# A change to a kernel

A Trainium2 kernel in raw Bass. Each change is traced through the code before it is run; then its result is given, and at the end why.

## The inputs

The reference program's inputs, by name, type and shape:

~~~text
x: float32 [12500, 64]
src: int32 [212500]
dst: int32 [212500]
edge_attr_64: float32 [212500, 64]
L0_gnn_W: float32 [64, 128]
L0_gnn_attn_l: float32 [2, 64]
L0_gnn_attn_r: float32 [2, 64]
L0_gnn_bn_gamma: float32 [64]
L0_gnn_bn_beta: float32 [64]
L1_gnn_W1: float32 [64, 64]
L1_gnn_a1s: float32 [64]
L1_gnn_a1d: float32 [64]
L1_gnn_b1: float32 [64]
L1_gnn_W2: float32 [64, 64]
L1_gnn_a2s: float32 [64]
L1_gnn_a2d: float32 [64]
L1_gnn_b2: float32 [64]
L1_gnn_W3: float32 [64, 64]
L1_gnn_a3s: float32 [64]
L1_gnn_a3d: float32 [64]
L1_gnn_b3: float32 [64]
~~~

## The kernel

This version passes the check below. Parts that the changes do not touch are left out, as marked.

~~~python
from contextlib import ExitStack
import concourse.bass as bass
from concourse import mybir
F32 = mybir.dt.float32
I32 = mybir.dt.int32
BF16 = mybir.dt.bfloat16
ALU = mybir.AluOpType
ACT = mybir.ActivationFunctionType
AX = mybir.AxisListType
P = 128
D = 64
NB = 125
Q = 18
CAP = P * Q
GROUP = 4
BANK = 512
CHUNKS = -(-Q // GROUP)
SLOPE = 0.2
EPS = 1e-5
BIG = float(2 ** 80)
ROW = D + 2
def bcast(ap, axis, count):
    wide = ap.unsqueeze(axis)
    shape = list(wide.shape)
    shape[axis] = count
    return wide.to_broadcast(shape)
def chunk_cols(g):
    return range(g * GROUP, min((g + 1) * GROUP, Q))
class Constants:
    def __init__(self, nc, ctx):
        def sb(name, shape, dt=F32):
            return ctx.enter_context(nc.sbuf_tensor(name, shape, dt))
        self.ident = sb("ident", [P, P])
        self.ones = sb("ones", [P, P])
        self.iota_nodes = sb("iota_nodes", [P, NB])
        self.eps = sb("eps", [P, 1])
        self.last_unit = sb("last_unit", [1, 1], I32)
        self.nc = nc
        self.taken = []
    def sem(self, name):
        self.taken.append(self.nc.alloc_semaphore(name=name))
        return self.taken[-1]
    def end_phase(self):
        self.nc.clear_and_free_semaphores(self.taken)
        self.nc.all_engine_barrier()
        self.taken = []
def wait_apart(eng, sem, value, passed):
    eng.wait_ge(sem, value)
    eng.sem_inc(passed, 1)
def own_steps(eng, chain, base=0):
    count = {}
    def step(ins, signal=None):
        signal, before = (chain, base) if signal is None else (signal, 0)
        count[id(signal)] = count.get(id(signal), 0) + 1
        ins.then_inc(signal, 1)
        eng.wait_ge(signal, before + count[id(signal)])
    step.taken = lambda: count[id(chain)]
    return step
def list_units(nc, con, dst, unit_ints, unit_floats, n_nodes, n_edges):
# ... lines 60 to 65 left out
    with ExitStack() as ctx:
        def sb(name, shape, dt=F32):
            return ctx.enter_context(nc.sbuf_tensor(name, shape, dt))
        def ps(name):
            return ctx.enter_context(nc.psum_tensor(name, [P, BANK], F32))
# ... lines 71 to 113 left out
        MADE = 13
        with nc.Block() as block:
            @block.sync
            def _(sp):
                def rows_of(off):
                    return dst[off:off + n_edges].rearrange("(p j) -> p j", p=rows)
                sp.dma_start(dst_rows[:, :], rows_of(0)).then_inc(dst_loaded, 16)
                sp.dma_start(dst_next[:, :], rows_of(1)).then_inc(dst_loaded, 16)
                sp.wait_ge(list_made, 4)
                sp.dma_start(unit_ints.rearrange("(p c) k -> p c k", p=P), ints[:, :, :]).then_inc(stored, 16)
                sp.dma_start(unit_floats.rearrange("(p c) k -> p c k", p=P), floats[:, :, :]).then_inc(stored, 16)
                sp.wait_ge(stored, 32)
            @block.gpsimd
            def _(gp):
                def iota(out, pattern, base=0, channel=0):
                    gp.iota(out, pattern, base=base, channel_multiplier=channel,
                            allow_small_or_imprecise_dtypes=True).then_inc(const_made, 1)
                def where(out, compare, fill, base, n, column=-1):
                    gp.affine_select(out=out, in_=out, compare_op=compare, fill=fill, base=base,
                                     pattern=[[column, n]], channel_multiplier=-column
                                     ).then_inc(const_made, 1)
# ... lines 135 to 219 left out
def layer_norm_relu(e, step, con, x, out, square, small, nb, to_act, from_act):
    mean, var, rstd = small
    step(e.tensor_reduce(mean, x, AX.X, ALU.add))
    step(e.tensor_scalar(mean, mean, 1.0 / D, None, ALU.mult))
    step(e.tensor_tensor(out, x, bcast(mean, 2, D), ALU.subtract), to_act)
    e.wait_ge(from_act, 1)
    step(e.tensor_reduce(var, square, AX.X, ALU.add), to_act)
    e.wait_ge(from_act, 2)
    step(e.reciprocal(rstd, rstd))
    step(e.tensor_tensor(out, out, bcast(rstd, 2, D), ALU.mult), to_act)
def layer_norm_act(ac, con, out, final, square, small, to_act, from_act, seen):
    mean, var, rstd = small
    ac.wait_ge(to_act, seen + 1)
    ac.activation(square, out, ACT.Square).then_inc(from_act, 1)
    ac.wait_ge(to_act, seen + 2)
    ac.activation(rstd, var, ACT.Sqrt, bias=con.eps[0:NB, 0:1], scale=1.0 / D).then_inc(from_act, 1)
    ac.wait_ge(to_act, seen + 3)
    ac.activation(final, out, ACT.Relu).then_inc(from_act, 1)
# ... lines 238 to 273 left out
def first_nodes(nc, con, x, attn_l, attn_r, w, table, heads, n_nodes):
    nb = n_nodes // NB
    with ExitStack() as ctx:
        def sb(name, shape, dt=F32):
            return ctx.enter_context(nc.sbuf_tensor(name, shape, dt))
        def ps(name):
            return ctx.enter_context(nc.psum_tensor(name, [P, BANK], F32))
# ... lines 281 to 296 left out
            def _(sp):
                sp.dma_start(xs[:, :, :], x.rearrange("(p b) d -> p b d", p=NB)).then_inc(loaded, 16)
                sp.dma_start(ws[:, :], w).then_inc(w_loaded, 16)
                for k, a in enumerate((attn_l, attn_r)):
                    sp.dma_start(wp[:, k, :], a.rearrange("h d -> (h d)").partition_broadcast(D)
                                 ).then_inc(w_loaded, 16)
                sp.wait_ge(products_copied, groups)
                sp.dma_start(table.rearrange("(p b) d -> p b d", p=NB), rows_out[:, :, :]).then_inc(stored, 16)
                sp.wait_ge(stored, 16)
            @block.vector
            def _(ve):
                step = own_steps(ve, chain)
                ve.wait_ge(w_loaded, 48)
                step(ve.tensor_tensor(wp[:, :, :], wp[:, :, :], bcast(ws[:, :], 1, 2), ALU.mult))
                step(ve.tensor_reduce(wa[:, :], wp[:, :, :].rearrange("p k (h d) -> p (k h) d", h=heads), AX.X,
                                      ALU.add), wa_made)
                ve.wait_ge(loaded, 16)
                layer_norm_relu(ve, step, con, xs[:, :, :], hs[:, :, :], sq[:, :, :], small, nb, to_act, from_act)
            @block.scalar
            def _(ac):
                layer_norm_act(ac, con, hs[:, :, :], rows_out[:, :, 0:D], sq[:, :, :], small, to_act, from_act, 0)
                node_products_copy(ac, ps_t, ps_o, h_t, rows_out[:, :, D:], 2 * heads, nb, turned, turned_copied,
                                   multiplied, products_copied)
            @block.tensor
            def _(te):
                te.wait_ge(wa_made, 1)
                node_products_pe(te, con, rows_out, ps_t, ps_o, h_t, wa[:, :], 2 * heads, nb, from_act, 3, turned,
                                 turned_copied, multiplied, products_copied)
def extend_weights(nc, sb, name, w, a_src, a_dst):
    return sb(name + "_wx", [D, ROW]), sb(name + "_as", [D, D]), sb(name + "_ad", [D, D]), sb(name + "_wp", [D, D])
def load_extended(sp, ext, w, a_src, a_dst, loaded):
    wx, a_s, a_d, _ = ext
    sp.dma_start(wx[:, 0:D], w).then_inc(loaded, 16)
    sp.dma_start(a_s[:, :], a_src.partition_broadcast(D)).then_inc(loaded, 16)
    sp.dma_start(a_d[:, :], a_dst.partition_broadcast(D)).then_inc(loaded, 16)
def make_extended(ve, step, ext):
    wx, a_s, a_d, wp = ext
    for k, a in enumerate((a_s, a_d)):
        step(ve.tensor_tensor(wp[:, :], wx[:, 0:D], a[:, :], ALU.mult))
        step(ve.tensor_reduce(wx[:, D + k:D + k + 1], wp[:, :], AX.X, ALU.add))
def middle_nodes(nc, con, x, h0, gamma, beta, w, a_src, a_dst, x_mid, table, n_nodes):
    nb = n_nodes // NB
    with ExitStack() as ctx:
        def sb(name, shape, dt=F32):
            return ctx.enter_context(nc.sbuf_tensor(name, shape, dt))
        def ps(name):
            return ctx.enter_context(nc.psum_tensor(name, [P, BANK], F32))
# ... lines 344 to 361 left out
        def by_feature(t):
            return t[:, :, :].rearrange("p b d -> p d b")
        with nc.Block() as block:
            @block.sync
            def _(sp):
                sp.dma_start(hs[:, :, :], h0.rearrange("(p b) d -> p b d", p=NB)).then_inc(loaded, 16)
                sp.dma_start(xs[:, :, :], x.rearrange("(p b) d -> p b d", p=NB)).then_inc(loaded, 16)
                sp.dma_start(gm[:, :], gamma.partition_broadcast(NB)).then_inc(loaded, 16)
                sp.dma_start(bt[:, :], beta.partition_broadcast(NB)).then_inc(loaded, 16)
                load_extended(sp, ext, w, a_src, a_dst, w_loaded)
                sp.wait_ge(mid_made, 1)
                sp.dma_start(x_mid.rearrange("(p b) d -> p b d", p=NB), xs[:, :, :]).then_inc(stored, 16)
                sp.wait_ge(products_copied, groups)
                sp.dma_start(table.rearrange("(p b) d -> p b d", p=NB), rows_out[:, :, :]).then_inc(stored, 16)
                sp.wait_ge(stored, 32)
# ... lines 377 to 396 left out
            def _(ac):
                ac.wait_ge(centred, 1)
                ac.activation(sq[:, :, :], hs[:, :, :], ACT.Square).then_inc(squared, 1)
                ac.wait_ge(summed, 2)
                ac.activation(root[:, :], ps_stat[0:NB, 0:D], ACT.Sqrt, bias=con.eps[0:NB, 0:1],
                              scale=1.0 / n_nodes).then_inc(rooted, 1)
                layer_norm_act(ac, con, hs[:, :, :], hs[:, :, :], sq[:, :, :], small, to_act, from_act, 0)
                node_products_copy(ac, ps_t, ps_o, h_t, rows_out, ROW, nb, turned, turned_copied,
                                   multiplied, products_copied)
            @block.tensor
            def _(te):
                for k in range(2):
                    te.wait_ge(part_made, k + 1)
                    te.matmul(ps_stat[0:NB, 0:D], con.ones[0:NB, 0:NB], part[:, :]).then_inc(summed, 1)
                te.wait_ge(w_made, 4)
                node_products_pe(te, con, hs, ps_t, ps_o, h_t, ext[0][:, :], ROW, nb, from_act, 3, turned,
                                 turned_copied, multiplied, products_copied)
def attention_layer(nc, con, name, units, src, dst, table, out, edge_attr=None, attn_l=None, w_out=None,
                    bias=None, residual=None, next_weights=None):
    unit_ints, unit_floats = units
    first = edge_attr is not None
    heads = 2 if first else 1
    row = D + 2 * heads
    part = D + 1
    vals = 2 * heads
    out_cols = D if (first or residual is not None) else ROW
    OUT_LAG = 3 if residual is None else 2
    PARTS = 3
    SCORE_AT = BANK // 2
    PROJ_AT = P
    MAX_AT = BANK // 2
    with ExitStack() as ctx:
        def sb(tag, shape, dt=F32):
            return ctx.enter_context(nc.sbuf_tensor(f"{name}_{tag}", shape, dt))
        def ps(tag):
            return ctx.enter_context(nc.psum_tensor(f"{name}_{tag}", [P, BANK], F32))
        def sem(tag):
            return con.sem(f"{name}_{tag}")
        def two(make, tag, *args):
            return [make(f"{tag}{k}", *args) for k in range(2)]
# ... lines 437 to 465 left out
        result_t = sb("result_t", [heads * D, NB])
        if first:
            edges = two(sb, "edges", [P, Q, D])
            pairs_t = sb("pairs_t", [P, Q // 2, P])
# ... lines 470 to 480 left out
            if residual is not None:
                res_sb = two(sb, "res_sb", [NB, D])
            else:
                ext = extend_weights(nc, sb, "ext", *next_weights)
        ps_big = [ps(f"ps_big{g}") for g in range(CHUNKS)]
        ps_edge, ps_acc, ps_out = ps("ps_edge"), ps("ps_acc"), ps("ps_out")
        int_loaded, idx_loaded, meta_loaded, own_loaded, gathered, stored, edges_loaded, res_loaded = (
            two(sem, tag) for tag in ("int_loaded", "idx_loaded", "meta_loaded", "own_loaded",
                                      "gathered", "stored", "edges_loaded", "res_loaded"))
        rows_taken = two(sem, "rows_taken")
        store_int_loaded, w_loaded, w_made, state_set = (
            sem("store_int_loaded"), sem("w_loaded"), sem("w_made"), sem("state_set"))
        chain = sem("chain")
        passed_sp, passed_gp, passed_te = sem("passed_sp"), sem("passed_gp"), sem("passed_te")
        local_made, onehot_built, turned, onehot_copied, mask_made = (
            sem("local_made"), sem("onehot_built"), sem("turned"), sem("onehot_copied"), sem("mask_made"))
        pairs_turned, pairs_copied, scored, scores_copied, scores_ready = (
            sem("pairs_turned"), sem("pairs_copied"), sem("scored"), sem("scores_copied"), sem("scores_ready"))
        masked_made, columns_maxed, maxima_turned = (
            sem("masked_made"), sem("columns_maxed"), sem("maxima_turned"))
        split_made, expanded, logits_made, weights_made = (
            sem("split_made"), sem("expanded"), sem("logits_made"), sem("weights_made"))
        rows_weighted, aggregated = sem("rows_weighted"), sem("aggregated")
        result_made, result_turned, result_copied, projected, out_made = (
            sem("result_made"), sem("result_turned"), sem("result_copied"), sem("projected"), sem("out_made"))
        def last_pair(eng):
            last = eng.value_load(con.last_unit[0:1, 0:1], min_val=0, max_val=unit_ints.shape[0] - 3)
            return eng.snap(last // 2)
        def unit_pairs(eng):
            return eng.snap(last_pair(eng) + 1)
        with nc.Block() as block:
            @block.sync
            def _(sp):
                last = last_pair(sp)
                pairs = sp.snap(last + 1)
                def node0_of(ints):
                    return sp.value_load(ints[0:1, 0:1], min_val=0, max_val=table.shape[0] - NB)
                def window(array, edge0):
                    return array[bass.ds(edge0, CAP)].rearrange("(p t) -> p t", p=P)
                def wait_used(sem, value, wait):
                    if wait:
                        wait_apart(sp, sem, value, passed_sp)
                def load_unit(u, h, k, wait):
                    sp.dma_start(unit_int[h][:, :], unit_ints[bass.ds(u, 1), :]).then_inc(int_loaded[h], 16)
                    wait_apart(sp, int_loaded[h], 16 * k + 16, passed_sp)
                    node0 = node0_of(unit_int[h])
                    edge0 = sp.value_load(unit_int[h][0:1, 1:2], min_val=0, max_val=src.shape[0] - CAP)
                    wait_used(gathered[h], 16 * Q * k, wait)
                    sp.dma_start(idx[h][:, :], window(src, edge0)).then_inc(idx_loaded[h], 16)
                    wait_used(onehot_built, 2 * k + h - 1, wait)
                    sp.dma_start(dst_ids[h][:, :], window(dst, edge0)).then_inc(meta_loaded[h], 16)
                    wait_used(rows_weighted, 2 * k + h - 1, wait)
                    sp.dma_start(unit_par[h][:, :], unit_floats[bass.ds(u, 1), :].to_broadcast([P, 4])
                                 ).then_inc(meta_loaded[h], 16)
                    if first:
                        sp.dma_start(edges[h][:, :, :], edge_attr[bass.ds(edge0, CAP), :]
                                     .rearrange("(p t) d -> p t d", p=P)).then_inc(edges_loaded[h], 16)
                    sp.dma_start(own[h][:, :], table[bass.ds(node0, NB), :]).then_inc(own_loaded[h], 16)
                def load_residual(n, h):
                    if residual is not None:
                        node0 = node0_of(unit_int[h])
                        if not (isinstance(n, int) and n == 0):
                            wait_apart(sp, out_made, n, passed_sp)
                        sp.dma_start(res_sb[h][:, :], residual[bass.ds(node0, NB), :]
                                     ).then_inc(res_loaded[h], 16)
                def store(u, h, k):
                    sp.dma_start(store_int[:, :], unit_ints[bass.ds(u, 1), :]).then_inc(store_int_loaded, 16)
                    wait_apart(sp, store_int_loaded, 16 * u + 16, passed_sp)
                    node0 = node0_of(store_int)
                    wait_apart(sp, stored[1 - h], 16 * k + 32 + 16 * h, passed_sp)
                    wait_apart(sp, out_made, u + OUT_LAG, passed_sp)
                    sp.dma_start(out[bass.ds(node0, NB), :], out_sb[h][:, :]).then_inc(stored[h], 16)
                if first:
                    for half in range(2):
                        sp.dma_start(w_cols[half * D:(half + 1) * D, :], w_out).then_inc(w_loaded, 16)
                        sp.dma_start(w_heads[half * D:(half + 1) * D, :], w_out[:, half * D:(half + 1) * D]
                                     ).then_inc(w_loaded, 16)
                    sp.dma_start(al[:, :], attn_l.rearrange("h d -> (h d)").partition_broadcast(P)
                                 ).then_inc(w_loaded, 16)
                else:
                    sp.dma_start(bias_sb[:, :], bias.partition_broadcast(NB)).then_inc(w_loaded, 16)
                    if next_weights:
                        load_extended(sp, ext, *next_weights, w_loaded)
                for h in range(2):
                    sp.sem_inc(stored[h], 32)
                sp.sem_inc(res_loaded[1], 16)
                load_unit(0, 0, 0, False)
                load_unit(1, 1, 0, False)
                for h in range(2):
                    load_residual(h, h)
                    load_unit(2 + h, h, 1, True)
                with sp.Fori(0, last) as i:
                    for h in range(2):
                        n = sp.snap(2 * i + 2 + h)
                        load_residual(n, h)
                        load_unit(n + 2, h, i + 2, True)
                        store(sp.snap(2 * i + h), h, i)
                for h in range(2):
                    store(sp.snap(2 * last + h), h, last)
                for h in range(2):
                    wait_apart(sp, idx_loaded[h], 16 * pairs + 16, passed_sp)
                    wait_apart(sp, meta_loaded[h], 32 * pairs + 32, passed_sp)
                    wait_apart(sp, own_loaded[h], 16 * pairs + 16, passed_sp)
                    if first:
                        wait_apart(sp, edges_loaded[h], 16 * pairs + 16, passed_sp)
                    wait_apart(sp, stored[h], 16 * pairs + 32, passed_sp)
            @block.gpsimd
            def _(gp):
                pairs = unit_pairs(gp)
                with gp.Fori(0, pairs) as i:
                    for h in range(2):
                        gp.wait_ge(rows_taken[h], i + 1)
                        wait_apart(gp, idx_loaded[h], 16 * i + 16, passed_gp)
                        for t in range(Q):
                            gp.indirect_dma_start(rows_in[h][:, t, :], None, table[:, :],
                                                  bass.IndirectOffsetOnAxis(ap=idx[h][:, t:t + 1], axis=0)
                                                  ).then_inc(gathered[h], 16)
            @block.vector
            def _(ve):
                pairs = unit_pairs(ve)
                STEPS = 20 if first else 23
                ve.wait_ge(w_loaded, 5 * 16 if first else 4 * 16 if next_weights else 16)
                if first:
                    step = own_steps(ve, w_made)
                    step(ve.tensor_tensor(al[:, :], al[:, :], w_cols[:, :], ALU.mult))
                    step(ve.tensor_reduce(wl[:, :], al[:, :].rearrange("p (h d) -> p h d", h=heads), AX.X,
                                          ALU.add))
                    step(ve.memset(pair_w[:, :], 0.0))
                    step(ve.tensor_copy(pair_w[0:D, 0:heads], wl[0:D, :]))
                    step(ve.tensor_copy(pair_w[D:P, heads:2 * heads], wl[D:P, :]))
                elif next_weights:
                    make_extended(ve, own_steps(ve, w_made), ext)
                step = own_steps(ve, state_set)
                step(ve.memset(acc[:, :], 0.0))
                step(ve.memset(rescale[1][:, :], 0.0))
                step(ve.memset(max_state[:, :], 0.0))
                step(ve.memset(ps_acc[0:NB, 0:heads * part], 0.0))
                if residual is not None:
                    step(ve.memset(res_sb[1][:, :], 0.0))
                step(ve.memset(ps_out[:, :], 0.0))
                ve.sem_inc(result_turned, 1)
                def build_onehot(n, k, h):
                    ve.wait_ge(meta_loaded[h], 32 * k + 32)
                    ve.tensor_scalar(dst_local[:, :], dst_ids[h][:, :], unit_par[h][:, 0:1], None,
                                     ALU.subtract).then_inc(local_made, 1)
                    ve.wait_ge(local_made, n + 1)
                    ve.tensor_tensor(onehot[h][:, :, :], bcast(con.iota_nodes[:, :], 1, Q),
                                     bcast(dst_local[:, :], 2, NB), ALU.is_equal).then_inc(onehot_built, 1)
                def finish(i, h, n, step):
                    ve.wait_ge(weights_made, 2 * n + 2)
                    for hd in range(heads):
                        span = slice(hd * part, (hd + 1) * part)
                        step(ve.scalar_tensor_tensor(acc[:, span], acc[:, span], rescale[1 - h][:, hd:hd + 1],
                                                     ps_acc[0:NB, span], ALU.mult, ALU.add))
                    step(ve.tensor_scalar(inverse[:, :], acc[:, D::part], 1e-16, None, ALU.add))
                    step(ve.reciprocal(inverse[:, :], inverse[:, :]))
                    if first:
                        step(ve.tensor_scalar(result[:, 0:D], acc[:, 0:D], inverse[:, 0:1], None, ALU.mult))
                        ve.tensor_scalar(result[:, D:2 * D], acc[:, part:part + D], inverse[:, 1:2], None,
                                         ALU.mult).then_inc(result_made, 1)
                        return
                    ve.scalar_tensor_tensor(result[:, :], acc[:, 0:D], inverse[:, 0:1], bias_sb[:, :],
                                            ALU.mult, ALU.add).then_inc(result_made, 1)
                    if residual is not None:
                        ve.wait_ge(result_made, n + 1)
                        ve.wait_ge(res_loaded[1 - h], 16 * i + 16)
                        ve.wait_ge(stored[1 - h], 16 * i + 16 + 16 * h)
                        ve.tensor_tensor(out_sb[1 - h][:, :], result[:, :], res_sb[1 - h][:, :], ALU.add
                                         ).then_inc(out_made, 1)
                def begin(h, step):
                    carries, begins, low = (unit_par[h][0:NB, k:k + 1] for k in (1, 2, 3))
                    step(ve.tensor_copy(node_vals[:, 0:heads], own[h][:, D + heads:row]))
                    if first:
                        step(ve.tensor_scalar(max_before[:, :], max_state[:, :], carries, low, ALU.mult, ALU.add))
                        return
                    step(ve.tensor_tensor(self_max[:, :], own[h][:, D:D + 1], own[h][:, D + 1:D + 2], ALU.add))
                    step(ve.scalar_tensor_tensor(self_max[:, :], self_max[:, :], SLOPE, self_max[:, :],
                                                 ALU.mult, ALU.max))
                    step(ve.tensor_scalar(self_max[:, :], self_max[:, :], begins, None, ALU.mult))
                    step(ve.scalar_tensor_tensor(max_before[:, :], max_state[:, :], carries, self_max[:, :],
                                                 ALU.mult, ALU.add))
                def begin_sums(h, step):
                    carries, begins = (unit_par[h][0:NB, k:k + 1] for k in (1, 2))
                    ve.tensor_scalar(self_row[:, 0:D], own[h][:, 0:D], begins, None, ALU.mult)
                    step(ve.tensor_copy(self_row[:, D:part], begins))
                    step(ve.scalar_tensor_tensor(acc[:, :], acc[:, :], carries, self_row[:, :],
                                                 ALU.mult, ALU.add))
                def weigh(i, h, n, k_next, step):
                    ve.wait_ge(gathered[h], 16 * Q * i + 16 * Q)
                    ve.wait_ge(own_loaded[h], 16 * i + 16)
                    if first:
                        ve.wait_ge(scores_copied, n + 1)
                        ve.wait_ge(edges_loaded[h], 16 * i + 16)
                        ve.tensor_tensor(scores_sum[:, :, :], edge_scores[:, :, :], rows_in[h][:, :, D:D + heads],
                                         ALU.add).then_inc(scores_ready, 1)
                        ve.tensor_tensor(edges[h][:, :, :], edges[h][:, :, :], rows_in[h][:, :, 0:D], ALU.add
                                         ).then_inc(rows_taken[h], 1)
                    begin(h, step)
                    ve.wait_ge(aggregated, n + 1)
                    build_onehot(n + 1, k_next, 1 - h)
                    finish(i, h, n, step)
                    if not first:
                        begin_sums(h, step)
                    for hd in range(heads):
                        ve.wait_ge(masked_made, heads * n + hd + 1)
                        ve.tensor_reduce(column_max[:, hd, :], masked[:, hd, :, :].rearrange("p t n -> p n t"),
                                         AX.X, ALU.max).then_inc(columns_maxed, 1)
                    ve.wait_ge(maxima_turned, n + 1)
                    step(ve.tensor_reduce(max_src[:, :], ps_acc[0:NB, MAX_AT:MAX_AT + heads * P]
                                          .rearrange("p (h e) -> p h e", h=heads), AX.X, ALU.max))
                    step(ve.tensor_tensor(max_unit[:, :], node_vals[:, 0:heads], max_src[:, :], ALU.add))
                    step(ve.scalar_tensor_tensor(max_unit[:, :], max_unit[:, :], SLOPE, max_unit[:, :],
                                                 ALU.mult, ALU.max))
                    step(ve.tensor_tensor(node_vals[:, heads:vals], max_before[:, :], max_unit[:, :], ALU.max))
                    step(ve.tensor_copy(node_split[:, 0, :], node_vals[:, :]))
                    step(ve.tensor_tensor(rest[:, :], node_vals[:, :], node_split[:, 0, :], ALU.subtract))
                    step(ve.tensor_copy(node_split[:, 1, :], rest[:, :]))
                    ve.tensor_tensor(node_split[:, 2, :], rest[:, :], node_split[:, 1, :], ALU.subtract
                                     ).then_inc(split_made, 1)
                    step(ve.tensor_tensor(rescale[h][:, :], max_before[:, :], node_vals[:, heads:vals],
                                          ALU.subtract))
                    step(ve.tensor_copy(max_state[:, :], node_vals[:, heads:vals]))
                    ve.wait_ge(expanded, n + 1)
                    step(ve.tensor_reduce(edge_vals[:, :, :], ps_edge[:, 0:Q * PARTS * vals]
                                          .rearrange("p (t s k) -> p t k s", s=PARTS, k=vals), AX.X, ALU.add))
                    scores = scores_sum[:, :, :] if first else rows_in[h][:, :, D:D + 1]
                    step(ve.tensor_tensor(logits[:, :, :], scores, edge_vals[:, :, 0:heads], ALU.add))
                    step(ve.scalar_tensor_tensor(logits[:, :, :], logits[:, :, :], SLOPE, logits[:, :, :],
                                                 ALU.mult, ALU.max))
                    step(ve.tensor_tensor(logits[:, :, :], logits[:, :, :], edge_vals[:, :, heads:vals],
                                          ALU.subtract))
                    ve.tensor_scalar(logits[:, :, :], logits[:, :, :], 0.0, None, ALU.min).then_inc(logits_made, 1)
                    ve.wait_ge(weights_made, 2 * n + 3)
                    rows = edges[h] if first else rows_in[h]
                    for hd in range(heads):
                        ins = ve.tensor_tensor(weighted[:, :, hd * part:hd * part + D], rows[:, :, 0:D],
                                               bcast(weights[:, :, hd], 2, D), ALU.mult)
                    if not first:
                        ins.then_inc(rows_taken[h], 1)
                    ve.tensor_copy(weighted[:, :, D::part], weights[:, :, :]).then_inc(rows_weighted, 1)
                for h in range(2):
                    ve.sem_inc(rows_taken[h], 1)
                build_onehot(0, 0, 0)
                with ve.Fori(0, pairs) as i:
                    for h in range(2):
                        n = ve.snap(2 * i + h)
                        step = own_steps(ve, chain, ve.snap(n * STEPS))
                        weigh(i, h, n, i + h, step)
                        assert step.taken() == STEPS, step.taken()
                n = ve.snap(2 * pairs)
                ve.wait_ge(aggregated, n + 1)
                finish(pairs, 0, n, own_steps(ve, chain, ve.snap(n * STEPS)))
            @block.scalar
            def _(ac):
                pairs = unit_pairs(ac)
                def copy_pairs(n):
                    ac.wait_ge(pairs_turned, n + 1)
                    for j0 in range(0, Q // 2, GROUP):
                        j1 = min(j0 + GROUP, Q // 2)
                        ins = ac.activation(
                            pairs_t[:, j0:j1, :],
                            ps_big[j0 // GROUP][:, 0:(j1 - j0) * P].rearrange("p (j e) -> p j e", e=P),
                            ACT.Copy)
                    ins.then_inc(pairs_copied, 1)
                def copy_scores(n):
                    ac.wait_ge(scored, n + 1)
                    ac.activation(edge_scores[:, :, :], ps_out[:, SCORE_AT:SCORE_AT + Q * heads]
                                  .rearrange("p (t k) -> p t k", k=heads), ACT.Copy
                                  ).then_inc(scores_copied, 1)
                def make_mask(n, h):
                    ac.wait_ge(onehot_built, n + 1)
                    ac.activation(mask[:, :, :], onehot[h][:, :, :], ACT.Copy, bias=-BIG, scale=BIG
                                  ).then_inc(mask_made, 1)
                def copy_result(n):
                    if residual is None:
                        ac.wait_ge(result_turned, n + 1)
                        ac.activation(result_t[:, :], ps_out[0:heads * D, 0:NB], ACT.Copy if first else ACT.Relu
                                      ).then_inc(result_copied, 1)
                def copy_out(i, h, n):
                    if residual is None:
                        ac.wait_ge(projected, n + 1)
                        ac.wait_ge(stored[h], 16 * i + 16)
                        ac.activation(out_sb[h][:, :], ps_out[0:NB, PROJ_AT:PROJ_AT + out_cols], ACT.Copy,
                                      scale=1.0 / heads).then_inc(out_made, 1)
                ac.sem_inc(weights_made, 1)
                ac.wait_ge(state_set, 2)
                ac.activation(rescale[1][:, :], rescale[1][:, :], ACT.Exp).then_inc(weights_made, 1)
                if first:
                    copy_pairs(0)
                    copy_scores(0)
                make_mask(0, 0)
                with ac.Fori(0, pairs) as i:
                    for h in range(2):
                        n = ac.snap(2 * i + h)
                        ac.wait_ge(mask_made, n + 1)
                        if first:
                            ac.wait_ge(scores_ready, n + 1)
                        else:
                            ac.wait_ge(gathered[h], 16 * Q * i + 16 * Q)
                        for hd in range(heads):
                            for t in range(Q):
                                score = scores_sum[:, t, hd:hd + 1] if first else rows_in[h][:, t, D:D + 1]
                                ins = ac.activation(masked[:, hd, t, :], mask[:, t, :], ACT.Identity, bias=score)
                            ins.then_inc(masked_made, 1)
                        ac.wait_ge(turned, n + 1)
                        for g in range(CHUNKS):
                            cols = len(chunk_cols(g)) * P
                            ins = ac.activation(onehot_t[:, g * BANK:g * BANK + cols], ps_big[g][0:NB, 0:cols],
                                                ACT.Copy)
                        ins.then_inc(onehot_copied, 1)
                        copy_result(n)
                        if first:
                            copy_pairs(n + 1)
                        if not first:
                            ac.wait_ge(masked_made, n + 1)
                            make_mask(n + 1, 1 - h)
                        ac.wait_ge(logits_made, n + 1)
                        ac.activation(weights[:, :, :], logits[:, :, :], ACT.Exp).then_inc(weights_made, 1)
                        ac.activation(rescale[h][:, :], rescale[h][:, :], ACT.Exp).then_inc(weights_made, 1)
                        copy_out(i, h, n)
                        if first:
                            copy_scores(n + 1)
                            make_mask(n + 1, 1 - h)
                for h in range(2):
                    n = ac.snap(2 * pairs + h)
                    copy_result(n)
                    copy_out(pairs, h, n)
            @block.tensor
            def _(te):
                pairs = unit_pairs(te)
                def turn_pairs(n, k, h):
                    te.wait_ge(edges_loaded[h], 16 * k + 16)
                    for j in range(Q // 2):
                        ins = te.transpose(ps_big[j // GROUP][:, j % GROUP * P:(j % GROUP + 1) * P],
                                           edges[h][:, 2 * j:2 * j + 2, :].rearrange("p t d -> p (t d)"),
                                           con.ident[:, :])
                    ins.then_inc(pairs_turned, 1)
                def score_pairs(n):
                    te.wait_ge(pairs_copied, n + 1)
                    for j in range(Q // 2):
                        at = SCORE_AT + 2 * heads * j
                        ins = te.matmul(ps_out[:, at:at + 2 * heads], pairs_t[:, j, :], pair_w[:, :])
                    ins.then_inc(scored, 1)
                def turn_onehot(n, h):
                    te.wait_ge(onehot_built, n + 1)
                    for t in range(Q):
                        ins = te.transpose(ps_big[t // GROUP][0:NB, t % GROUP * P:(t % GROUP + 1) * P],
                                           onehot[h][:, t, :], con.ident[:, :])
                    ins.then_inc(turned, 1)
                def project(n):
                    if residual is None:
                        te.wait_ge(result_copied, n + 1)
                        te.matmul(ps_out[0:NB, PROJ_AT:PROJ_AT + out_cols], result_t[:, :],
                                  w_heads[:, :] if first else ext[0][:, :]).then_inc(projected, 1)
                def turn_result(n):
                    if residual is None:
                        te.wait_ge(out_made, n + 1)
                        wait_apart(te, result_made, n + 1, passed_te)
                        te.transpose(ps_out[0:heads * D, 0:NB], result[:, :], con.ident[0:NB, 0:NB]
                                     ).then_inc(result_turned, 1)
                te.sem_inc(aggregated, 1)
                te.wait_ge(result_turned, 1)
                if first:
                    te.wait_ge(w_made, 5)
                    turn_pairs(0, 0, 0)
                    score_pairs(0)
                elif next_weights:
                    te.wait_ge(w_made, 4)
                turn_onehot(0, 0)
                with te.Fori(0, pairs) as i:
                    for h in range(2):
                        n = te.snap(2 * i + h)
                        te.wait_ge(onehot_copied, n + 1)
                        if first:
                            turn_pairs(n + 1, i + h, 1 - h)
                        te.wait_ge(columns_maxed, heads * n + heads)
                        for hd in range(heads):
                            ins = te.transpose(ps_acc[0:NB, MAX_AT + hd * P:MAX_AT + (hd + 1) * P],
                                               column_max[:, hd, :], con.ident[:, :])
                        ins.then_inc(maxima_turned, 1)
                        if first:
                            score_pairs(n + 1)
                        te.wait_ge(split_made, n + 1)
                        for t in range(Q):
                            ins = te.matmul(ps_edge[:, PARTS * vals * t:PARTS * vals * (t + 1)],
                                            onehot_t[:, t * P:(t + 1) * P],
                                            node_split[:, :, :].rearrange("p s k -> p (s k)"))
                        ins.then_inc(expanded, 1)
                        project(n)
                        turn_onehot(n + 1, 1 - h)
                        if first:
                            te.wait_ge(scores_copied, n + 2)
                        turn_result(n)
                        te.wait_ge(rows_weighted, n + 1)
                        for t in range(Q):
                            ins = te.matmul(ps_acc[0:NB, 0:heads * part], onehot[h][:, t, :], weighted[:, t, :],
                                            start=t == 0, stop=t == Q - 1)
                        ins.then_inc(aggregated, 1)
                n = te.snap(2 * pairs)
                project(n)
                turn_result(n)
                project(te.snap(n + 1))
def graph_network(nc, n_nodes, n_edges, x, src, dst, edge_attr, w0, attn_l, attn_r, gamma, beta, w1, a1s,
                  a1d, b1, w2, a2s, a2d, b2, w3, a3s, a3d, b3, out):
    blocks = n_nodes // NB
    rounds = -(-n_edges // CAP)
    grid = -(-(blocks * rounds + 2) // P) * P
    def dram(name, shape, dt=F32):
        return nc.dram_tensor(name, shape, dt).ap()
    unit_ints, unit_floats = dram("unit_ints", (grid, 2), I32), dram("unit_floats", (grid, 4))
    h_in = dram("h_in", (n_nodes, D + 4))
    h_heads, x_mid = dram("h_heads", (n_nodes, D)), dram("x_mid", (n_nodes, D))
    tables = [dram(f"table{k}", (n_nodes, ROW)) for k in range(3)]
    units = unit_ints, unit_floats
    with ExitStack() as ctx:
        con = Constants(nc, ctx)
        list_units(nc, con, dst, unit_ints, unit_floats, n_nodes, n_edges)
        con.end_phase()
        first_nodes(nc, con, x, attn_l, attn_r, w0, h_in, 2, n_nodes)
        con.end_phase()
        attention_layer(nc, con, "heads", units, src, dst, h_in, h_heads,
                        edge_attr=edge_attr, attn_l=attn_l, w_out=w0)
        con.end_phase()
        middle_nodes(nc, con, x, h_heads, gamma, beta, w1, a1s, a1d, x_mid, tables[0], n_nodes)
        plain = [(b1, (w2, a2s, a2d)), (b2, (w3, a3s, a3d)), (b3, None)]
        for k, (bias, following) in enumerate(plain):
            con.end_phase()
            attention_layer(nc, con, f"plain{k}", units, src, dst, tables[k],
                            tables[k + 1] if following else out, bias=bias, next_weights=following,
                            residual=None if following else x_mid)
NAMES = ["x", "src", "dst", "edge_attr_64", "L0_gnn_W", "L0_gnn_attn_l", "L0_gnn_attn_r", "L0_gnn_bn_gamma",
         "L0_gnn_bn_beta", "L1_gnn_W1", "L1_gnn_a1s", "L1_gnn_a1d", "L1_gnn_b1", "L1_gnn_W2", "L1_gnn_a2s",
         "L1_gnn_a2d", "L1_gnn_b2", "L1_gnn_W3", "L1_gnn_a3s", "L1_gnn_a3d", "L1_gnn_b3"]
def kernel(**inputs):
    import numpy as np
    import concourse.bacc as bacc
    from concourse.bass_utils import run_bass_kernel_spmd
    arrays = {name: np.ascontiguousarray(inputs[name]) for name in NAMES}
    n_nodes, n_edges = arrays["x"].shape[0], arrays["src"].shape[0]
    for name, fill in (("src", 0), ("dst", 2 * n_nodes), ("edge_attr_64", 0)):
        a = arrays[name]
        arrays[name] = np.concatenate([a, np.full((CAP,) + a.shape[1:], fill, a.dtype)])
    nc = bacc.Bacc("TRN2", target_bir_lowering=False, num_devices=1)
    args = [nc.dram_tensor("in_" + name, arrays[name].shape, mybir.dt.from_np(arrays[name].dtype),
                           kind="ExternalInput").ap() for name in NAMES]
    out = nc.dram_tensor("out", (n_nodes, D), F32, kind="ExternalOutput").ap()
    graph_network(nc, n_nodes, n_edges, *args, out)
    r = run_bass_kernel_spmd(nc, [{"in_" + name: arrays[name] for name in NAMES}], core_ids=[0])
    return r.results[0]["out"]
~~~

## The check

Each version is built for the chip and then run in the instruction-level simulator with its race detector on. The run must end, and the outputs must be finite and agree with the reference within bounds. A version can fail by a data race, a semaphore race, a deadlock, NaN or inf, wrong values, a read of memory that it has not written, or a refusal by the build. The simulator fills memory that was never written with NaN and refuses most reads of bytes that still belong to an earlier tile.

## Change 1, to the kernel above

~~~diff
--- before.py
+++ after.py
@@ -678,8 +678,8 @@
                     begin(h, step)
                     ve.wait_ge(aggregated, n + 1)
                     build_onehot(n + 1, k_next, 1 - h)
-                    finish(i, h, n, step)
                     if not first:
+                        finish(i, h, n, step)
                         begin_sums(h, step)
                     for hd in range(heads):
                         ve.wait_ge(masked_made, heads * n + hd + 1)
@@ -700,6 +700,8 @@
                     step(ve.tensor_tensor(rescale[h][:, :], max_before[:, :], node_vals[:, heads:vals],
                                           ALU.subtract))
                     step(ve.tensor_copy(max_state[:, :], node_vals[:, heads:vals]))
+                    if first:
+                        finish(i, h, n, step)
                     ve.wait_ge(expanded, n + 1)
                     step(ve.tensor_reduce(edge_vals[:, :, :], ps_edge[:, 0:Q * PARTS * vals]
                                           .rearrange("p (t s k) -> p t k s", s=PARTS, k=vals), AX.X, ALU.add))
@@ -858,8 +860,6 @@
                             ins = te.transpose(ps_acc[0:NB, MAX_AT + hd * P:MAX_AT + (hd + 1) * P],
                                                column_max[:, hd, :], con.ident[:, :])
                         ins.then_inc(maxima_turned, 1)
-                        if first:
-                            score_pairs(n + 1)
                         te.wait_ge(split_made, n + 1)
                         for t in range(Q):
                             ins = te.matmul(ps_edge[:, PARTS * vals * t:PARTS * vals * (t + 1)],
@@ -867,6 +867,8 @@
                                             node_split[:, :, :].rearrange("p s k -> p (s k)"))
                         ins.then_inc(expanded, 1)
                         project(n)
+                        if first:
+                            score_pairs(n + 1)
                         turn_onehot(n + 1, 1 - h)
                         if first:
                             te.wait_ge(scores_copied, n + 2)
~~~

### Trace

1. Hunks, in order.
 - Vector, `weigh`: with `first`, `finish(i, h, n, step)` leaves its place before `column_max`. It touches acc, ps_acc columns 0:130, rescale[1-h], inverse, result, `chain` and `result_made`.
 - Vector, `weigh`: the same call comes back after the `max_state` copy and before the wait on `expanded`.
 - Tensor: `score_pairs(n + 1)` leaves its place before the `split_made` wait. It waits `pairs_copied`, writes ps_out columns 256:292 and increments `scored`.
 - Tensor: it comes back after `project(n)` and before `turn_onehot(n + 1, 1 - h)`.

2. Does the moved `finish` still read good sums in ps_acc? PE now transposes maxima into columns 256:512 before Vector reads 0:130. An fp32 transpose into the bank may clear has_written bits but not data, by the Trainium skill's PSUM page. Bank overlap: `ve.wait_ge(maxima_turned, n + 1)` precedes the new place. The next PE write of ps_acc is the aggregation after `te.wait_ge(rows_weighted, n + 1)`, which Vector increments after `finish`. Its group opens with `start=t == 0`. Closed both ways.

3. Rescale buffers. At n=0, h=0, Vector writes rescale[0], then `finish` reads rescale[1], whose Exp is covered by `weights_made` >= 2. At n=1, it writes rescale[1] and reads rescale[0]; the wait is 4, which unit 0's two Exps supply. At n=2 the wait is 6. The read of rescale[1] in unit 0 is completed by its `step` wait before unit 1 overwrites it. Closed.

4. Step count. For two heads `finish` takes two acc steps, the add, the reciprocal and one result step: five, as before. The others are begin 2 and the max/split/rescale part 9 (max_src, two max_unit, node_vals, split 0, rest, split 1, rescale, max_state), then logits 4. Total 20, equal to `STEPS`. The chain base `n * STEPS` holds.

5. Can the later `result_made` deadlock? PE needs `result_made` n+1 only at `turn_result(n)`. Vector reaches `finish` after incrementing `split_made`, needing nothing PE does after that. At n=0, PE makes expanded=1 and projects the initial contents. Vector finishes unit 0 and makes logits. ACT runs `copy_out(0)` then `copy_scores(1)`, and PE continues. The previous `turn_result` is before `aggregated` n+1, so overwriting result is ordered too.

6. Can the moved `score_pairs` deadlock? For n=0 it needs pairs_copied=2. PE issued `turn_pairs(1, ...)` earlier, and ACT does `copy_pairs(1)` before `logits_made`. ACT's later `copy_scores(1)` needs scored=2, which PE reaches without waiting on ACT's copy_out. A middle trip has the same relative counts. At the last, n=2*pairs-1, it takes the trailing unit's edges as before. No cycle.

7. ps_big: does `turn_onehot(n + 1)` overwrite pairs not yet copied? `score_pairs(n + 1)` still stands before it and waits `pairs_copied` n+2. Closed by that wait.

8. ps_out is one bank: result at 0:125, projection at 128:192, scores at 256:292. Against `copy_result(n)`, the new score writes are ordered, because ACT's `copy_pairs(n + 1)` follows it and PE waits both `result_copied` and `pairs_copied`.

9. Is `copy_out` also ordered against them? ACT waits `projected` n+1, then reads `ps_out[0:NB, PROJ_AT:PROJ_AT + out_cols]`. PE increments `projected` in `project(n)` and now goes straight to the nine matmuls into `ps_out[:, at:at + 2 * heads]`. Their only wait is `pairs_copied` n+2, which ACT supplies before its `logits_made` wait, earlier than `copy_out`. At n=0: projected=1 and pairs_copied=2 permit PE; projected=1, logits_made=1 and stored permit ACT. ACT waits `scored` 2 only in `copy_scores(1)`, after `copy_out(0)`. Vector's logits path needs `expanded`, from before `project`, and gives no edge from the score matmuls.

10. Could another wait close it? `te.wait_ge(scores_copied, n + 2)` and the `out_made` wait in `turn_result` come after the score matmuls. Formerly score writes preceded `project(n)`, so PE order and `projected` covered the pair, and nothing wrote ps_out before `copy_out` ended. Now PE writes and ACT reads one bank, partitions 0:125, unordered. The PSUM page says different columns still collide in one bank and quadrant, and asks for guards by bank. The usual timing may put the matmuls well before the logits are done, but no semaphore makes it so.

11. Weighing: Vector's move closes on counts, buffers and banks. The columns in ps_out are disjoint, so a value error is not the first expectation. The fault is the missing order between `score_pairs(n + 1)` and `copy_out(n)` in the two-head layer, from the first unit onward. A race detector that treats PSUM by bank should report it. The left-out phases are untouched. Forecast: a data race, as a PSUM bank conflict on ps_out.

Verdict before the run: it fails with a data race (chance of passing: 10 in 100).

### Result

The version failed with a data race.

~~~text
PsumBankConflict: PSUM bank conflict (core 0): Activation READ(heads_ps_out) and the earlier PE WRITE(heads_ps_out) both use PSUM bank 7, partitions 0-31, and nothing orders them: the earlier instruction is PE instruction #353 and engine Activation is only synchronized with PE instructions through #344.
Prior Instruction I-2010 :  PE Matmult out=[dt.float32@heads_ps_out_set+288:[[512, 128], [1, 4]]] in=[dt.float32@heads_pair_w_set:[[4, 128], [1, 4]], dt.float32@heads_pairs_t_set+1024:[[1152, 128], [1, 128]]] start_tensor_calc=True stop_tensor_calc=True tile_size=(128, 128) tile_position=(0, 0)  update:S[heads_scored]++1
Current Instruction I-1797 : ACT Activation wait:S[heads_stored0]>=R[Activation_tmp_1794] out=[dt.float32@heads_out_sb0_set:[[64, 125], [1, 64]]] in=[dt.float32@heads_ps_out_set+128:[[512, 125], [1, 64]], 0, 0.5, 0] func=ActivationFunctionType.Copy  update:S[heads_out_made]++1
~~~

## Trying a fix

Steps 9 and 10 found this: the Activation READ of `heads_ps_out` is `copy_out(n)`, the earlier PE WRITE (#353, synchronized only through #344) a `score_pairs(n + 1)` matmul in bank 7. PE must wait for `out_made` n+1 before the moved call, which keeps its new place.

~~~diff
--- before.py
+++ after.py
@@ -869,4 +869,5 @@
                         project(n)
                         if first:
+                            te.wait_ge(out_made, n + 1)
                             score_pairs(n + 1)
                         turn_onehot(n + 1, 1 - h)
~~~

`copy_out(n)` increments `out_made` when its read ends, so the score matmuls come after it. It needs `projected` n+1, logits and an old store, none of them later PE work, so no cycle forms. Later `out_made` increments come from the same engine, in order. The remaining risk is a second fault behind the first, such as `finish` reading `ps_acc` after the maxima transposes; steps 2 to 5 make that unlikely. Chance of passing: 90 in 100.

The patched version passed the check.

The run confirms, in the simulator and not on a chip, that the wait orders each `copy_out(n)` before the next score matmuls, so it cures the fault. Both moves stay. The scores, and `turn_onehot(n + 1)` behind them, can no longer overlap the logits, the exponentials and `copy_out(n)`. Calling `score_pairs(n + 1)` between the `expanded` increment and `project(n)` would let `projected` cover the pair; no run tested that.

## Why change 1 failed

One engine at a time may access a PSUM bank and quadrant; the Trainium skill's PSUM page gives this rule. Before the change the score matmuls preceded the one that increments `projected`, and the next ps_out write waited for `scores_copied` and `out_made`. By that page an overlapping TensorE write and ScalarE read raise `PSUM_COLLISION`, and the read mostly returns wrong data. On a chip the harm needs an overlap in time.

The trace in hindsight. Steps 9 and 10 decided it and hold: the first found the pair with no wait between its two sides, and the second ruled out the later waits and named the bank rule. The recount gives 2 + 5 + 9 + 4 = 20 steps, and 256 + 36 = 292 for the end of the scores. The patched version keeps both moves and passes, which supports steps 2 to 7 on the moved `finish`, the step count and ps_big in the simulator only. For deadlock it supports step 6 only with the added wait on `out_made` in place. The deciding steps used printed lines alone.

To carry over. When a PE write is moved past the matmul whose semaphore releases another engine's PSUM read, check that some wait still orders it against that read, by whole bank and quadrant and not by columns.
